# A change to a kernel

A Trainium2 kernel in raw Bass. Each change is traced through the code before it is run; then its result is given, and at the end why.

## The inputs

The reference program's inputs, by name, type and shape:

~~~text
x: float32 [2, 2048, 512]
cond_2048: float32 [2, 1024]
mask_BxSx1_fk1: float32 [2, 2048, 1]
L0_cond_ln_w: float32 [512]
L0_cond_ln_b: float32 [512]
L0_cond_Wq: float32 [512, 512]
L0_cond_bq: float32 [512]
L0_cond_Wk: float32 [512, 512]
L0_cond_bk: float32 [512]
L0_cond_Wv: float32 [512, 512]
L0_cond_bv: float32 [512]
L0_cond_W_emb: float32 [1024, 1024]
L0_cond_b_emb: float32 [1024]
L0_cond_ln2_w: float32 [512]
L0_cond_ln2_b: float32 [512]
L0_cond_W_out: float32 [512, 512]
L0_cond_b_out: float32 [512]
~~~

## The kernel

This version passes the check below. Parts that the changes do not touch are left out, as marked.

~~~python
from contextlib import ExitStack
import concourse.bass as bass
from concourse import mybir
F32 = mybir.dt.float32
F32R = mybir.dt.float32r
U32 = mybir.dt.uint32
I32 = mybir.dt.int32
ALU = mybir.AluOpType
ACT = mybir.ActivationFunctionType
AX_X = mybir.AxisListType.X
P = 128
EPS = 1e-5
# ... lines 13 to 15 left out
STAT_STEPS = 20
def cond_linear_attention(nc, x, cond, mask, ln_w, ln_b, wq, bq, wk, bk, wv, bv, w_emb, b_emb,
                          ln2_w, ln2_b, w_out, b_out, out):
    B, S, D = x.shape
    TE = cond.shape[1]
    DH = 64
    NB = D // P
    C = 4 * P
    NT = C // P
    NC = S // C
    NTE = TE // P
# ... lines 27 to 33 stand in the diff
    LNW, LNB, BK, LN2W, LN2B, BEMB = 0, NB, 2 * NB, 3 * NB, 4 * NB, 5 * NB
    COND = BEMB + 2 * NB
    ROWS = COND + B * NTE
    with ExitStack() as ctx:
        def sb(name, shape, dt=F32):
            return ctx.enter_context(nc.sbuf_tensor(name, shape, dt))
        def sem(name):
            return ctx.enter_context(nc.semaphore(name))
        ps = ctx.enter_context(nc.psum_tensor("ps", [P, 8, 512], F32))
        A, BB = 0, 4
        wk_hi, wk_lo = sb("wk_hi", [P, NB, D], F32R), sb("wk_lo", [P, NB, D], F32R)
        wq_hi, wq_lo = sb("wq_hi", [P, NB, D], F32R), sb("wq_lo", [P, NB, D], F32R)
        wo_hi, wo_lo = sb("wo_hi", [P, NB, D], F32R), sb("wo_lo", [P, NB, D], F32R)
        wv_sc = sb("wv_sc", [P, NB, D])
        bq_all, bv_all, bo_all = (sb(n, [P, D]) for n in ("bq_all", "bv_all", "bo_all"))
# ... lines 49 to 52 left out
        semb = sb("semb", [P, NTE, B])
        semb_t = sb("semb_t", [P, B * NTE])
        emb_cols = sb("emb_cols", [P, B, 2 * NB])
        ab = sb("ab", [P, B, 2, NB])
        x_in = sb("x_in", [P, NT, D])
        z = sb("z", [P, NT, D])
        z_hi, z_lo = sb("z_hi", [P, NT, D], F32R), sb("z_lo", [P, NT, D], F32R)
        zT_hi, zT_lo = sb("zT_hi", [P, NB, C], F32R), sb("zT_lo", [P, NB, C], F32R)
        mrow, pen = sb("mrow", [P, C]), sb("pen", [P, C])
        pen_bias = sb("pen_bias", [P, 2, C])
        kT = sb("kT", [P, 2, C])
        ekT = sb("ekT", [P, 2, C])
        ekTm = sb("ekTm", [P, NB, C])
        ek_hi, ek_lo = sb("ek_hi", [P, NT, D], F32R), sb("ek_lo", [P, NT, D], F32R)
        qs = sb("qs", [P, 2, D])
        qmax = sb("qmax", [P, 2, H])
        eq = sb("eq", [P, NC * NT, D])
        g_acc = sb("g_acc", [P, NB, D])
        att = sb("att", [P, NB, YW])
        kmax, kmax_new, nmax, dmax, alpha = (sb(n, [P, NB]) for n in ("kmax", "kmax_new", "nmax", "dmax", "alpha"))
        zs, zs_new = sb("zs", [P, 2, NB]), sb("zs_new", [P, 2, NB])
        rz = sb("rz", [P, NB])
        def stat_tiles(n):
            return {"raw": sb(n + "_raw", [P, NT, 6]), "mv": sb(n + "_mv", [P, NT, 2]),
                    "v": sb(n + "_v", [P, NT]), "bits": sb(n + "_bits", [P, NT], U32),
                    "y": sb(n + "_y", [P, NT], I32), "a": sb(n + "_a", [P, NT]),
                    "b": sb(n + "_b", [P, NT]), "r": sb(n + "_r", [P, NT]),
                    "shift": sb(n + "_shift", [P, NT])}
        xst, yst = stat_tiles("xst"), stat_tiles("yst")
# ... lines 82 to 97 stand in the diff
            k_ps k_max k_nmax k_exp k_masked k_shift k_saved k_alpha zs_step
            ek_ps ek_hi_ok ek_lo_ok g_ps g_ok q_ps q_sum q_max q_shift q_exp reset_ok
            rz_ok gT_ps gT_ok att_ps att_step
            eqT_ps eqT_ok y_ps y_rec y_ok ystat y_norm yn_ok ynT_ps u_ok th_ok h_ok h_hi_ok h_lo_ok
            o_ps o_ok res_b""".split()
# ... lines 103 to 108 stand in the diff
        @block.sync
        def _(sp):
            def load_x(i):
                sp.dma_start(x_in[:], x_tok[:, bass.ts(i, NT), :]).then_inc(s["x_ok"], 16)
            def load_mask(i):
# ... lines 114 to 122 stand in the diff
                sp.wait_ge(s["k_masked"], NB * i + NB)
                load_mask(i + 1)
# ... lines 125 to 129 left out
            for v, to in ((bq, bq_all), (bv, bv_all), (b_out, bo_all)):
                sp.dma_start(to[:], v.rearrange("(o d) -> o d", o=1).broadcast_to([P, D])).then_inc(s["bias_in"], 16)
            sp.dma_start(wo_raw, w_out.rearrange("(c p) n -> p c n", p=P)).then_inc(s["wo_in"], 16)
            for b in range(B):
                i0 = b * NC
# ... lines 135 to 146 stand in the diff
                for g in range(i0, i0 + NC):
                    for t in range(NT):
                        sp.wait_ge(s["o_ok"], NT * g + t + 1)
                        sp.dma_start(out_tok[:, NT * g + t, :], res[:, t, :]).then_inc(stored[t], 16)
                        if g + 1 < i0 + NC:
                            if t:
                                sp.wait_ge(stored[t - 1], 16 * g + 16)
                                load_res(g + 1, t - 1)
# ... lines 155 to 160 stand in the diff
        def _(act):
            def copy(o, i, done, scale=1.0):
                act.activation(o, i, ACT.Copy, scale=scale).then_inc(s[done], 1)
# ... lines 164 to 168 left out
            def normalise_x(i):
                act.wait_ge(s["x_norm"], i + 1)
                for t in range(NT):
                    act.activation(z[:, t, :], x_in[:, t, :], ACT.Identity, bias=xst["shift"][:, t:t + 1],
                                   scale=xst["r"][:, t:t + 1]).then_inc(s["z_ok"], 1)
# ... lines 174 to 203 left out
            def exp_q(i, c, t):
                act.wait_ge(s["q_shift"], NT * i + t + 1)
# ... lines 206 to 212 stand in the diff
                z_high(i)
                act.wait_ge(s["k_shift"], i + 1)
# ... lines 215 to 231 stand in the diff
                    copy(eqT[:, j, :], ps[:, BB + j, :], "eqT_ok")
# ... lines 233 to 239 stand in the diff
                for f in range(NB):
# ... lines 241 to 246 stand in the diff
                    act.activation(th[f], u[f], ACT.Tanh, scale=0.5).then_inc(s["th_ok"], 1)
            def h_high(g):
                for f in range(NB):
                    act.wait_ge(s["h_ok"], NB * g + f + 1)
                    copy(hT[g % 2][0][:, f, :], th[f], "h_hi_ok")
# ... lines 252 to 256 left out
            act.wait_ge(s["wq_in"], 16)
            for f in range(NB):
                copy(wq_hi[:, f, :], wq_raw[:, f, :], "wq_hi_ok", ln_weight(f))
            zT_high(0, BB)
# ... lines 261 to 267 stand in the diff
                    for f in range(NB):
                        copy(wo_hi[:, f, :], wo_raw[:, f, :], "wo_hi_ok", 0.5)
                    act.wait_ge(s["bias_ps"], 3)
# ... lines 271 to 297 stand in the diff
                if b + 1 < B:
                    zT_high(i0 + NC, A)
                    act.wait_ge(s["o_ps"], NT * (i0 + NC))
        @block.gpsimd
        def _(pool):
# ... lines 303 to 306 left out
            pool.wait_ge(s["bias_in"], 48)
            for b in range(B):
                with pool.Fori(b * NC, b * NC + NC) as i:
                    for t in range(NT):
# ... lines 311 to 335 stand in the diff
                here()
                link(dve.tensor_scalar(st["v"][:], st["mv"][:, :, 1], EPS, None, ALU.add))
                here()
                link(dve.tensor_scalar(st["bits"][:], st["v"][:].bitcast(U32), 1, None, ALU.logical_shift_right))
                here()
                link(dve.tensor_scalar(st["y"][:], st["bits"][:], -1.0, float(RSQRT_SEED), ALU.mult, ALU.add))
                root = st["y"][:].bitcast(F32)
                for k in range(3):
                    here()
                    link(dve.scalar_tensor_tensor(out=st["a"][:], in0=root, scalar=-0.5, in1=root, op0=ALU.mult, op1=ALU.mult))
                    here()
                    link(dve.tensor_tensor(st["b"][:], st["a"][:], st["v"][:], ALU.mult))
                    here()
                    link(dve.scalar_tensor_tensor(out=st["r"][:], in0=st["b"][:], scalar=1.5, in1=root, op0=ALU.add, op1=ALU.mult))
                    root = st["r"][:]
                here()
                dve.scalar_tensor_tensor(out=st["shift"][:], in0=st["mv"][:, :, 0], scalar=-1.0, in1=root,
                                         op0=ALU.mult, op1=ALU.mult).then_inc(s[done], 1)
# ... lines 354 to 360 stand in the diff
                    dve.wait_ge(s["penb_ok"], NB * i)
                dve.tensor_scalar(pen[:], mrow[:], 1.0, MASK_PENALTY, ALU.subtract, ALU.mult).then_inc(s["pen_ok"], 1)
            def zT_low(i, bank):
# ... lines 364 to 388 left out
            def g_phase(i):
                for j in range(NB):
                    dve.wait_ge(s["k_alpha"], i + 1)
# ... lines 392 to 413 stand in the diff
                dve.wait_ge(s["k_shift"], i + 1)
                dve.tensor_copy(kmax[:], kmax_new[:]).then_inc(s["k_saved"], 1)
                dve.wait_ge(s["k_alpha"], i + 1)
                dve.wait_ge(s["k_masked"], NB * i + NB)
# ... lines 418 to 433 stand in the diff
                    dve.wait_ge(s["g_ok"], NB * NC * b)
                    dve.wait_ge(s["k_saved"], NC * b)
                    dve.wait_ge(s["att_step"], 6 * b)
                    dve.wait_ge(s["embT_ps"], 1)
                dve.memset(kmax[:], -LEAST)
                dve.memset(zs[:], 0.0)
                dve.memset(g_acc[:], 0.0).then_inc(s["reset_ok"], 1)
                dve.wait_ge(s["reset_ok"], b + 1)
# ... lines 442 to 448 stand in the diff
                    for k, w in ((0, LN2W), (1, LN2B)):
                        dve.scalar_tensor_tensor(out=ab[:, b, k, :], in0=emb_cols[:, b, 0:NB], scalar=1.0,
                                                 in1=cols[:, w:w + NB], op0=ALU.add, op1=ALU.mult).then_inc(s["ab_step"], 1)
                    dve.wait_ge(s["ab_step"], 3 * b + 2)
                    dve.tensor_tensor(ab[:, b, 1, :], ab[:, b, 1, :], emb_cols[:, b, NB:2 * NB],
                                      ALU.add).then_inc(s["ab_step"], 1)
# ... lines 455 to 506 stand in the diff
            dve.memset(att[0:DH, :, P:P + 1], 1.0).then_inc(s["att0"], 1)
            dve.memset(att[DH:P, :, P + 1:P + 2], 1.0).then_inc(s["att0"], 1)
            dve.wait_ge(s["vec_ps"], 1)
            dve.tensor_copy(cols[:], ps[:, 0, 0:ROWS]).then_inc(s["cols_ok"], 1)
# ... lines 511 to 532 left out
            dve.tensor_tensor(bq_all[:], bq_all[:], ps[:, 2, :], ALU.add).then_inc(s["bq_ok"], 1)
            dve.tensor_tensor(bv_all[:], bv_all[:], ps[:, 0, :], ALU.add).then_inc(s["bq_ok"], 1)
            dve.wait_ge(s["bq_ok"], 2)
# ... lines 536 to 543 stand in the diff
                        dve.scalar_tensor_tensor(out=wo_lo[:, f, :], in0=wo_raw[:, f, :], scalar=0.5,
                                                 in1=wo_hi[:, f, :].bitcast(F32), op0=ALU.mult,
                                                 op1=ALU.subtract).then_inc(s["wo_lo_ok"], 1)
                    dve.wait_ge(s["sig_ok"], 1)
                    dve.scalar_tensor_tensor(out=semb_t[:], in0=semb_t[:], scalar=1.0, in1=cols[:, COND:ROWS],
                                             op0=ALU.add, op1=ALU.mult).then_inc(s["semb_step"], 1)
                    dve.wait_ge(s["semb_step"], 1)
# ... lines 551 to 585 stand in the diff
                pe.matmul(o, a[0], bb[0], start=start, stop=False)
                pe.matmul(o, a[0], bb[1], start=False, stop=False)
                return pe.matmul(o, a[1], bb[0], start=False, stop=stop)
            def turn(o, i):
                return pe.transpose(o, i, ident[0:i.shape[0], 0:i.shape[0]])
            def turn_z(i, bank, free):
                pe.wait_ge(s["z_ok"], NT * i + NT)
                for f in range(NB):
                    free(f)
                    for t in range(NT):
                        last = turn(blk(ps[:, bank + f, :], t), blk(z[:, t, :], f))
                    last.then_inc(s["zT_ps"], 1)
            def products_k(i, free):
                for j in range(NB):
                    free(j)
                    for f in range(NB):
                        if j == 0:
                            pe.wait_ge(s["zT_lo_ok"], NB * i + f + 1)
# ... lines 604 to 616 stand in the diff
                    for j in range(NB):
                        last = turn(blk(ps[:, A + t, :], j), blk(ekTm[:, j, :], t))
                    last.then_inc(s["ek_ps"], 1)
            def products_g(i):
                for t in range(NT):
                    pe.wait_ge(s["z_lo_ok"], NT * i + t + 1)
                    pe.wait_ge(s["ek_lo_ok"], NT * i + NT)
                    for j in range(NB):
                        last = split_product(ps[:, A + j, :], (blk(ek_hi[:, t, :], j), blk(ek_lo[:, t, :], j)),
# ... lines 626 to 628 left out
            def turn_q(g, free):
                pe.wait_ge(s["q_exp"], NT * g + NT)
                for j in range(NB):
                    free(j)
                    for t in range(NT):
                        last = turn(blk(ps[:, BB + j, :], t), blk(eq[:, (g % NC) * NT + t, :], j))
                    last.then_inc(s["eqT_ps"], 1)
            def products_y(g):
                pe.wait_ge(s["eqT_ok"], NB * g + NB)
                for t in range(NT):
                    if NT * g + t > 1:
                        pe.wait_ge(s["y_ok"], NT * g + t - 1)
                    for q in range(NB):
                        bank, at = A + 2 * (t % 2) + q // 2, (q % 2) * YS
                        last = pe.matmul(ps[:, bank, at:at + YW], blk(eqT[:, q, :], t), att[:, q, :], start=True, stop=True)
                    last.then_inc(s["y_ps"], 1)
            def turn_y(g, free):
                pe.wait_ge(s["yn_ok"], NT * g + NT)
# ... lines 647 to 653 stand in the diff
                    free(t)
                    for f in range(NB):
                        if t == 0:
                            pe.wait_ge(s["h_lo_ok"], NB * g + f + 1)
                        hi, lo = hT[g % 2]
                        last = split_product(ps[:, BB + t, :], (blk(hi[:, f, :], t), blk(lo[:, f, :], t)),
# ... lines 660 to 668 stand in the diff
            pe.wait_ge(s["ident_ok"], 1)
            pe.wait_ge(s["vec_in"], 7 * 16)
            turn(ps[:, 0, 0:ROWS], vec_rows[:]).then_inc(s["vec_ps"], 1)
            pe.wait_ge(s["lnb_ok"], NB)
            for bank, raw, got in ((1, wk_raw, "wk_in"), (2, wq_raw, "wq_in")):
                pe.wait_ge(s[got], 16)
                for f in range(NB):
                    last = pe.matmul(ps[:, bank, :], lnb_wide[:, f, :], raw[:, f, :], start=(f == 0), stop=(f == NB - 1))
                last.then_inc(s["bias_ps"], 1)
            pe.wait_ge(s["bk_row_ok"], 1)
            for j in range(NB):
                last = turn(blk(ps[:, 3, :], j), blk(bk_rows, j))
# ... lines 681 to 684 left out
            for f in range(NB):
                last = pe.matmul(ps[:, 0, :], lnb_wide[:, f, :], wv_raw[:, f, :], start=(f == 0), stop=(f == NB - 1))
            last.then_inc(s["bias_ps"], 1)
            pe.wait_ge(s["wk_lo_ok"], NB)
            for b in range(B):
                i0 = b * NC
# ... lines 691 to 697 stand in the diff
                turn_k(i0)
                with pe.Fori(1, NC - 1) as c:
# ... lines 700 to 762 stand in the diff
    "ln_w", "ln_b", "Wq", "bq", "Wk", "bk", "Wv", "bv", "W_emb", "b_emb", "ln2_w", "ln2_b", "W_out", "b_out")]
# ... lines 764 to 779 left out
~~~

## The check

Each version is built for the chip and then run in the instruction-level simulator with its race detector on. The run must end, and the outputs must be finite and agree with the reference within bounds. A version can fail by a data race, a semaphore race, a deadlock, NaN or inf, wrong values, a read of memory that it has not written, or a refusal by the build. The simulator fills memory that was never written with NaN and refuses most reads of bytes that still belong to an earlier tile. The race detector takes semaphore waits and drains, with what follows from them, as order. Queue order serves between TensorE's matmuls and transposes, except in the row-tile case below; on another engine it does not order a compute instruction's write after an earlier compute instruction's read, whatever the distance. It also counts as data races, when nothing orders them, two engines on one PSUM bank and 32-partition quadrant, reads included; two matmuls from different row tiles of one tiling mode into one bank and quadrant; and two Pool instructions in which different Q7 cores both read or both write the same 16 partitions, the cores being counted from each operand's start partition. A wait on an engine's compute instruction covers its earlier compute instructions. Most reads of SBUF or PSUM bytes last written under another tensor's name are refused, padding included.

## Change 1, to the kernel above

~~~diff
--- before.py
+++ after.py
@@ -27,7 +27,7 @@
     H = D // DH
     YW = P + 2
     YS = 2 * P
-    assert NT == 4 and NB == 4 and H == 8 and B == 2 and NC >= 4 and NTE == 8
+    assert NT == 4 and NB == 4 and H == 8 and B == 2 and NC == 4 and NTE == 8
     x_tok = x.rearrange("b (n p) d -> p (b n) d", p=P)
     out_tok = out.rearrange("b (n p) d -> p (b n) d", p=P)
     mask_row = mask.rearrange("b s o -> o (b s)")
@@ -82,16 +82,19 @@
         go = sb("go", [P, 1])
         res = sb("res", [P, NT, D])
         rec = sb("rec", [P, 2, H])
-        eqT, y, gT = z[:], ekTm[:], res[:]
+        eqT, gT = z[:], res[:]
+        y = [ekTm[:], x_in[:], ekTm[:], ekTm[:]]
         hT = [(ek_hi[:], ek_lo[:]), (z_hi[:], z_lo[:])]
         u = [kT[:, 0, :], kT[:, 1, :], qs[:, 0, :], qs[:, 1, :]]
         th = [ekT[:, 0, :], ekT[:, 1, :], pen_bias[:, 0, :], pen_bias[:, 1, :]]
-        wemb = u + th
+        wemb = [kT[:, 0, :], kT[:, 1, :], ekT[:, 0, :], ekT[:, 1, :], pen_bias[:, 0, :], pen_bias[:, 1, :]] + \
+            [x_in[:, t, :] for t in range(NT)]
+        NW = len(wemb)
         emb_rows = g_acc[0:B, 0:2, :].rearrange("b k d -> b (k d)")
         wk_raw, wq_raw, wv_raw, wo_raw = g_acc[:], ekTm[:], wv_sc[:], res[:]
         bk_rows = qs[:, 0, :]
         lnb_wide = qs[:, 1, :].rearrange("p (c d) -> p c d", c=NB)
-        names = """vec_in wk_in wq_in wv_in wo_in wemb_in bias_in ident0 ident_ok ones_ok vec_ps cols_ok
+        names = """vec_in wk_in wq_in wv_in wo_in bias_in ident0 ident_ok ones_ok vec_ps cols_ok
             lnb_ok bias_ps bk_row_ok bk_ps bk_ok bq_ok wk_hi_ok wq_hi_ok wv_ok wo_hi_ok wk_lo_ok wq_lo_ok wo_lo_ok
             sig_ok semb_step semb_ok emb_ps emb_ok embT_ps embc_ok ab_step att0
             x_ok mask_ok pen_ok penb_ok xstat x_norm z_ok zT_ps zT_hi_ok zT_lo_ok z_hi_ok z_lo_ok
@@ -103,6 +106,7 @@
         s = {n: sem(n) for n in names}
         res_in = [sem(f"res_in{t}") for t in range(NT)]
         stored = [sem(f"stored{t}") for t in range(NT)]
+        wemb_in = [sem(f"wemb_in{n}") for n in range(2 * NTE)]
         def blk(t, n):
             return t[:, n * P:(n + 1) * P]
         block = ctx.enter_context(nc.Block())
@@ -114,9 +118,10 @@
                 sp.dma_start(mrow[:], mask_row[0:1, bass.ts(i, C)].broadcast_to([P, C])).then_inc(s["mask_ok"], 16)
             def load_res(g, t):
                 sp.dma_start(res[:, t, :], x_tok[:, NT * g + t, :]).then_inc(res_in[t], 16)
-            def load_wemb(h):
-                for t in range(NTE):
-                    sp.dma_start(wemb[t], w_emb[t * P:(t + 1) * P, h * D:(h + 1) * D]).then_inc(s["wemb_in"], 16)
+            def load_wemb(first, end):
+                for n in range(first, end):
+                    h, t = n // NTE, n % NTE
+                    sp.dma_start(wemb[n % NW], w_emb[t * P:(t + 1) * P, h * D:(h + 1) * D]).then_inc(wemb_in[n], 16)
             def next_chunk(i):
                 sp.wait_ge(s["z_ok"], NT * i + NT)
                 load_x(i + 1)
@@ -135,12 +140,12 @@
                 with sp.Fori(0, NC - 1) as c:
                     next_chunk(i0 + c)
                 if b == 0:
-                    next_chunk(i0 + NC - 1)
-                    sp.wait_ge(s["k_exp"], NB * NC)
-                    sp.wait_ge(s["q_exp"], NT * NC)
-                    load_wemb(0)
+                    sp.wait_ge(s["k_masked"], NB * NC)
+                    sp.wait_ge(s["z_ok"], NT * NC)
+                    load_mask(NC)
+                    load_wemb(0, NW)
                     sp.wait_ge(s["emb_ps"], 1)
-                    load_wemb(1)
+                    load_wemb(NW, 2 * NTE)
                 sp.wait_ge(s["att_ps"], b + 1)
                 for t in range(NT):
                     load_res(i0, t)
@@ -155,6 +160,9 @@
                     if g + 1 < i0 + NC:
                         sp.wait_ge(stored[NT - 1], 16 * g + 16)
                         load_res(g + 1, NT - 1)
+                    if g == i0 and b + 1 < B:
+                        sp.wait_ge(s["ynT_ps"], NB * (g + 2))
+                        load_x(i0 + NC)
             for t in range(NT):
                 sp.wait_ge(stored[t], 16 * B * NC)
         @block.scalar
@@ -206,7 +214,11 @@
                 to = eq[:, c * NT + t, :] if isinstance(c, int) else \
                     eq[:, bass.ds(c * NT + t, 1), :].rearrange("p o d -> p (o d)")
                 act.activation(to, qs[:, t % 2, :], ACT.Exp).then_inc(s["q_exp"], 1)
-            def phase1(i, c, first, nxt):
+            def ek_high(i):
+                for t in range(NT):
+                    act.wait_ge(s["ek_ps"], NT * i + t + 1)
+                    copy(ek_hi[:, t, :], ps[:, A + t, :], "ek_hi_ok")
+            def phase1(i, c, first, last):
                 k_phase(i)
                 if not first:
                     act.wait_ge(s["g_ps"], NB * i)
@@ -215,17 +227,14 @@
                 act.activation(alpha[:], dmax[:], ACT.Exp).then_inc(s["k_alpha"], 1)
                 exp_q(i, c, 0)
                 exp_q(i, c, 1)
-                if nxt:
+                if not last:
                     act.wait_ge(s["z_hi_ok"], NT * i + NT)
                     act.wait_ge(s["z_lo_ok"], NT * i + NT)
                     normalise_x(i + 1)
-                exp_q(i, c, 2)
-                exp_q(i, c, 3)
-                if nxt:
+                    exp_q(i, c, 2)
+                    exp_q(i, c, 3)
                     zT_high(i + 1, BB)
-                for t in range(NT):
-                    act.wait_ge(s["ek_ps"], NT * i + t + 1)
-                    copy(ek_hi[:, t, :], ps[:, A + t, :], "ek_hi_ok")
+                ek_high(i)
             def turn_q(g):
                 for j in range(NB):
                     act.wait_ge(s["eqT_ps"], NB * g + j + 1)
@@ -233,7 +242,8 @@
             def normalise_y(g):
                 act.wait_ge(s["y_norm"], g + 1)
                 for t in range(NT):
-                    act.activation(y[:, t, :], y[:, t, :], ACT.Identity, bias=yst["shift"][:, t:t + 1],
+                    y_t = y[g % NC][:, t, :]
+                    act.activation(y_t, y_t, ACT.Identity, bias=yst["shift"][:, t:t + 1],
                                    scale=yst["r"][:, t:t + 1]).then_inc(s["yn_ok"], 1)
             def scale_shift(b, g):
                 act.wait_ge(s["ab_step"], 3 * B)
@@ -241,6 +251,7 @@
                     act.wait_ge(s["ynT_ps"], NB * g + f + 1)
                     act.activation(u[f], ps[:, BB + f, :], ACT.Identity, bias=ab[:, b, 1, f:f + 1],
                                    scale=ab[:, b, 0, f:f + 1]).then_inc(s["u_ok"], 1)
+                for f in range(NB):
                     act.wait_ge(s["u_ok"], NB * g + f + 1)
                     if g:
                         act.wait_ge(s["h_lo_ok"], NB * (g - 1) + f + 1)
@@ -261,7 +272,7 @@
             act.wait_ge(s["bk_ok"], 1)
             for b in range(B):
                 i0 = b * NC
-                phase1(i0, 0, True, True)
+                phase1(i0, 0, True, False)
                 if b == 0:
                     act.activation(semb_t[:], cols[:, COND:ROWS], ACT.Tanh, scale=0.5).then_inc(s["sig_ok"], 1)
                     act.wait_ge(s["wo_in"], 16)
@@ -271,27 +282,35 @@
                     for f in range(NB):
                         copy(wv_sc[:, f, :], wv_raw[:, f, :], "wv_ok", ln_weight(f))
                 with act.Fori(1, NC - 1) as c:
-                    phase1(i0 + c, c, False, True)
-                phase1(i0 + NC - 1, NC - 1, False, False)
+                    phase1(i0 + c, c, False, False)
+                phase1(i0 + NC - 1, NC - 1, False, True)
                 act.wait_ge(s["z_hi_ok"], NT * (i0 + NC))
                 act.wait_ge(s["z_lo_ok"], NT * (i0 + NC))
                 turn_q(i0)
+                exp_q(i0 + NC - 1, NC - 1, 2)
                 act.wait_ge(s["wo_lo_ok"], NB)
                 if b:
                     for t in range(NT):
                         act.wait_ge(stored[t], 16 * i0)
                 for f in range(NB):
-                    act.wait_ge(s["gT_ps"], b + 1)
+                    act.wait_ge(s["gT_ps"], NB * b + f + 1)
                     copy(gT[:, f, :], ps[:, BB + f, :], "gT_ok")
+                exp_q(i0 + NC - 1, NC - 1, 3)
+                act.wait_ge(s["y_ps"], NT * (i0 + 1))
                 turn_q(i0 + 1)
                 normalise_y(i0)
-                for g in range(i0, i0 + NC):
+                act.wait_ge(s["y_ps"], NT * (i0 + 2))
+                turn_q(i0 + 2)
+                scale_shift(b, i0)
+                act.wait_ge(s["y_ps"], NT * (i0 + 3))
+                turn_q(i0 + 3)
+                normalise_y(i0 + 1)
+                h_high(i0)
+                for g in range(i0 + 1, i0 + NC):
                     scale_shift(b, g)
-                    if g + 2 < i0 + NC:
-                        turn_q(g + 2)
-                    h_high(g)
                     if g + 1 < i0 + NC:
                         normalise_y(g + 1)
+                    h_high(g)
                     if g + 2 == i0 + NC and b + 1 < B:
                         act.wait_ge(s["y_ps"], NT * (i0 + NC))
                         normalise_x(i0 + NC)
@@ -311,25 +330,32 @@
                         pool.wait_ge(s["z_hi_ok"], NT * i + t + 1)
                         pool.tensor_tensor(z_lo[:, t, :], z[:, t, :], z_hi[:, t, :].bitcast(F32),
                                            ALU.subtract).then_inc(s["z_lo_ok"], 1)
-                with pool.Fori(b * NC, b * NC + NC) as g:
-                    for t in range(NT):
-                        pool.wait_ge(res_in[t], 16 * g + 16)
-                        pool.tensor_tensor(res[:, t, :], res[:, t, :], bo_all[:], ALU.add).then_inc(s["res_b"], 1)
+                with pool.Fori(b * (NC // 2), b * (NC // 2) + NC // 2) as pair:
+                    for k in range(2):
+                        g = 2 * pair + k
+                        for f in range(NB):
+                            pool.wait_ge(s["h_hi_ok"], NB * g + f + 1)
+                            pool.tensor_tensor(hT[k][1][:, f, :], th[f], hT[k][0][:, f, :].bitcast(F32),
+                                               ALU.subtract).then_inc(s["h_lo_ok"], 1)
+                        for t in range(NT):
+                            pool.wait_ge(res_in[t], 16 * g + 16)
+                            pool.tensor_tensor(res[:, t, :], res[:, t, :], bo_all[:], ALU.add).then_inc(s["res_b"], 1)
         @block.vector
         def _(dve):
             def carry():
                 dve.memset(go[:], 0.0)
-            def rsqrt_stats(src, st, step, base, done):
-                n = 0
+            def tile_stats(src, st, t, step):
+                dve.bn_stats(st["raw"][:, t, :], src[:, t, :]).then_inc(s[step], 1)
+            def finish_stats(st, step, base, done, between=lambda k: None):
+                n = NT
                 def link(ins):
                     nonlocal n
                     n += 1
                     ins.then_inc(s[step], 1)
                 def here():
+                    between(n - 2 * NT)
                     dve.wait_ge(s[step], base + n)
-                for t in range(NT):
-                    link(dve.bn_stats(st["raw"][:, t, :], src[:, t, :]))
-                here()
+                dve.wait_ge(s[step], base + NT)
                 carry()
                 for t in range(NT):
                     link(dve.bn_aggr(st["mv"][:, t, :], st["raw"][:, t, :]))
@@ -354,7 +380,9 @@
                 assert n == STAT_STEPS, n
             def x_stats(i):
                 dve.wait_ge(s["x_ok"], 16 * i + 16)
-                rsqrt_stats(x_in, xst, "xstat", STAT_STEPS * i, "x_norm")
+                for t in range(NT):
+                    tile_stats(x_in, xst, t, "xstat")
+                finish_stats(xst, "xstat", STAT_STEPS * i, "x_norm")
             def penalty(i):
                 dve.wait_ge(s["mask_ok"], 16 * i + 16)
                 if not isinstance(i, int) or i:
@@ -392,22 +420,28 @@
                     dve.wait_ge(s["g_ps"], NB * i + j + 1)
                     dve.scalar_tensor_tensor(out=g_acc[:, j, :], in0=g_acc[:, j, :], scalar=alpha[:, j:j + 1],
                                              in1=ps[:, A + j, :], op0=ALU.mult, op1=ALU.add).then_inc(s["g_ok"], 1)
-            def q_phase(i):
-                for t in range(NT):
-                    n = NT * i + t + 1
-                    dve.wait_ge(s["q_ps"], n)
-                    if t >= 2:
-                        dve.wait_ge(s["q_exp"], NT * i + t - 1)
-                    dve.tensor_tensor(qs[:, t % 2, :], ps[:, BB + t, :], bq_all[:], ALU.add).then_inc(s["q_sum"], 1)
-                    q_heads = qs[:, t % 2, :].rearrange("p (h d) -> p h d", h=H)
-                    dve.wait_ge(s["q_sum"], n)
-                    dve.tensor_reduce(qmax[:, t % 2, :], q_heads, AX_X, ALU.max).then_inc(s["q_max"], 1)
-                    dve.wait_ge(s["q_max"], n)
-                    dve.tensor_tensor(q_heads, q_heads, qmax[:, t % 2, :].unsqueeze(2).broadcast_to([P, H, DH]),
-                                      ALU.subtract).then_inc(s["q_shift"], 1)
-            def phase1(i, first, nxt, nxt2):
+            def q_tile(i, t, bank):
+                n = NT * i + t + 1
+                dve.wait_ge(s["q_ps"], n)
+                if t >= 2:
+                    dve.wait_ge(s["q_exp"], NT * i + t - 1)
+                dve.tensor_tensor(qs[:, t % 2, :], ps[:, bank, :], bq_all[:], ALU.add).then_inc(s["q_sum"], 1)
+                q_heads = qs[:, t % 2, :].rearrange("p (h d) -> p h d", h=H)
+                dve.wait_ge(s["q_sum"], n)
+                dve.tensor_reduce(qmax[:, t % 2, :], q_heads, AX_X, ALU.max).then_inc(s["q_max"], 1)
+                dve.wait_ge(s["q_max"], n)
+                dve.tensor_tensor(q_heads, q_heads, qmax[:, t % 2, :].unsqueeze(2).broadcast_to([P, H, DH]),
+                                  ALU.subtract).then_inc(s["q_shift"], 1)
+            def ek_low(i):
+                for t in range(NT):
+                    dve.wait_ge(s["ek_hi_ok"], NT * i + t + 1)
+                    dve.tensor_tensor(ek_lo[:, t, :], ps[:, A + t, :], ek_hi[:, t, :].bitcast(F32),
+                                      ALU.subtract).then_inc(s["ek_lo_ok"], 1)
+            def phase1(i, first, left):
                 k_phase(i)
-                if not first:
+                if first:
+                    x_stats(i + 1)
+                else:
                     g_phase(i - 1)
                 dve.wait_ge(s["k_max"], NB * i + NB)
                 dve.tensor_tensor(dmax[:], kmax[:], kmax_new[:], ALU.subtract).then_inc(s["k_shift"], 1)
@@ -418,16 +452,16 @@
                 dve.tensor_tensor(zs[:], zs[:], alpha[:].unsqueeze(1).broadcast_to([P, 2, NB]), ALU.mult).then_inc(s["zs_step"], 1)
                 dve.wait_ge(s["zs_step"], 2 * i + 1)
                 dve.tensor_tensor(zs[:], zs[:], zs_new[:], ALU.add).then_inc(s["zs_step"], 1)
-                q_phase(i)
-                if nxt:
+                q_tile(i, 0, BB)
+                q_tile(i, 1, BB + 1)
+                if left:
+                    q_tile(i, 2, BB + 2)
+                    q_tile(i, 3, BB + 3)
                     zT_low(i + 1, BB)
-                for t in range(NT):
-                    dve.wait_ge(s["ek_hi_ok"], NT * i + t + 1)
-                    dve.tensor_tensor(ek_lo[:, t, :], ps[:, A + t, :], ek_hi[:, t, :].bitcast(F32),
-                                      ALU.subtract).then_inc(s["ek_lo_ok"], 1)
-                if nxt:
+                ek_low(i)
+                if left:
                     penalty(i + 1)
-                if nxt2:
+                if left > 1:
                     x_stats(i + 2)
             def reset(b):
                 if b:
@@ -442,7 +476,7 @@
             def condition_scale():
                 dve.wait_ge(s["embT_ps"], 1)
                 for b in range(B):
-                    dve.tensor_tensor(emb_cols[:, b, :], ps[:, 1, 0:2 * B * NB].rearrange("p (c b) -> p b c", b=B)[:, b, :],
+                    dve.tensor_tensor(emb_cols[:, b, :], ps[:, BB + 3, 0:2 * B * NB].rearrange("p (c b) -> p b c", b=B)[:, b, :],
                                       cols[:, BEMB:BEMB + 2 * NB], ALU.add).then_inc(s["embc_ok"], 1)
                 dve.wait_ge(s["embc_ok"], B)
                 for b in range(B):
@@ -455,52 +489,48 @@
             def att_blocks(b):
                 dve.wait_ge(s["zs_step"], 2 * NC * (b + 1))
                 dve.reciprocal(rz[:], zs[:, 0, :]).then_inc(s["rz_ok"], 1)
+                rows = [slice(DH * h, DH * h + DH) for h in range(2)]
+                part = [pen[r, 0:NB * DH].rearrange("p (q d) -> p q d", q=NB) for r in rows]
+                def of_head(t, h):
+                    return t[rows[h], :].rearrange("p (q h d) -> p q h d", q=NB, h=2)[:, :, h, :]
+                for h, r in enumerate(rows):
+                    dve.tensor_tensor(part[h], of_head(bv_all, h), zs[r, 1, :].unsqueeze(2).broadcast_to([DH, NB, DH]),
+                                      ALU.mult).then_inc(s["att_step"], 1)
                 dve.wait_ge(s["rz_ok"], b + 1)
                 dve.wait_ge(s["att_ps"], b + 1)
+                dve.wait_ge(s["att_step"], 6 * b + 2)
                 for h in range(2):
-                    r = slice(DH * h, DH * h + DH)
-                    n = 6 * b + 3 * h
-                    part = pen[r, 0:NB * DH].rearrange("p (q d) -> p q d", q=NB)
-                    bv_h = bv_all[r, :].rearrange("p (q h d) -> p q h d", q=NB, h=2)[:, :, h, :]
-                    kv = ps[r, 1, :].rearrange("p (q h d) -> p q h d", q=NB, h=2)[:, :, h, :]
-                    dve.tensor_tensor(part, bv_h, zs[r, 1, :].unsqueeze(2).broadcast_to([DH, NB, DH]),
-                                      ALU.mult).then_inc(s["att_step"], 1)
-                    dve.wait_ge(s["att_step"], n + 1)
-                    dve.tensor_tensor(part, part, kv, ALU.add).then_inc(s["att_step"], 1)
-                    dve.wait_ge(s["att_step"], n + 2)
-                    dve.tensor_tensor(att[r, :, DH * h:DH * h + DH], part,
+                    dve.tensor_tensor(part[h], part[h], of_head(ps[:, A + 1, :], h), ALU.add).then_inc(s["att_step"], 1)
+                dve.wait_ge(s["att_step"], 6 * b + 4)
+                for h, r in enumerate(rows):
+                    dve.tensor_tensor(att[r, :, DH * h:DH * h + DH], part[h],
                                       rz[r, :].unsqueeze(2).broadcast_to([DH, NB, DH]), ALU.mult).then_inc(s["att_step"], 1)
-            def y_phase(g):
-                for t in range(NT):
-                    n = NT * g + t + 1
-                    tile = ps[:, A + 2 * (t % 2):A + 2 * (t % 2) + 2, :].rearrange("p k (q c) -> p (k q) c", c=YS)
-                    rec_t = rec[:, t % 2, :].rearrange("p (q h) -> p q h", h=2)
-                    dve.wait_ge(s["y_ps"], n)
-                    if n > 2:
-                        dve.wait_ge(s["y_ok"], n - 2)
-                    dve.reciprocal(rec_t, tile[:, :, P:YW]).then_inc(s["y_rec"], 1)
-                    dve.wait_ge(s["y_rec"], n)
-                    dve.tensor_tensor(y[:, t, :].rearrange("p (q h d) -> p q h d", q=NB, h=2),
-                                      tile[:, :, 0:P].rearrange("p q (h d) -> p q h d", h=2),
-                                      rec_t.unsqueeze(3).broadcast_to([P, NB, 2, DH]), ALU.mult).then_inc(s["y_ok"], 1)
-            def y_stats(g):
-                dve.wait_ge(s["y_ok"], NT * g + NT)
-                rsqrt_stats(y, yst, "ystat", STAT_STEPS * g, "y_norm")
+            def y_tile(g, t):
+                n = NT * g + t + 1
+                tile = ps[:, A + 2 * (t % 2):A + 2 * (t % 2) + 2, :].rearrange("p k (q c) -> p (k q) c", c=YS)
+                rec_t = rec[:, t % 2, :].rearrange("p (q h) -> p q h", h=2)
+                dve.wait_ge(s["y_ps"], n)
+                if n > 2:
+                    dve.wait_ge(s["y_ok"], n - 2)
+                dve.reciprocal(rec_t, tile[:, :, P:YW]).then_inc(s["y_rec"], 1)
+                dve.wait_ge(s["y_rec"], n)
+                dve.tensor_tensor(y[g % NC][:, t, :].rearrange("p (q h d) -> p q h d", q=NB, h=2),
+                                  tile[:, :, 0:P].rearrange("p q (h d) -> p q h d", h=2),
+                                  rec_t.unsqueeze(3).broadcast_to([P, NB, 2, DH]), ALU.mult).then_inc(s["y_ok"], 1)
+            def y_tile_stats(g, t):
+                dve.wait_ge(s["y_ok"], NT * g + t + 1)
+                tile_stats(y[g % NC], yst, t, "ystat")
+            def y_finish(g, between=lambda k: None):
+                finish_stats(yst, "ystat", STAT_STEPS * g, "y_norm", between)
             def silu(g):
                 for f in range(NB):
                     dve.wait_ge(s["th_ok"], NB * g + f + 1)
                     dve.scalar_tensor_tensor(out=th[f], in0=th[f], scalar=1.0, in1=u[f],
                                              op0=ALU.add, op1=ALU.mult).then_inc(s["h_ok"], 1)
-            def h_low(g):
-                for f in range(NB):
-                    dve.wait_ge(s["h_hi_ok"], NB * g + f + 1)
-                    dve.tensor_tensor(hT[g % 2][1][:, f, :], th[f], hT[g % 2][0][:, f, :].bitcast(F32),
-                                      ALU.subtract).then_inc(s["h_lo_ok"], 1)
-            def out_phase(g):
-                for t in range(NT):
-                    dve.wait_ge(s["o_ps"], NT * g + t + 1)
-                    dve.wait_ge(s["res_b"], NT * g + t + 1)
-                    dve.tensor_tensor(res[:, t, :], ps[:, BB + t, :], res[:, t, :], ALU.add).then_inc(s["o_ok"], 1)
+            def out_tile(g, t):
+                dve.wait_ge(s["o_ps"], NT * g + t + 1)
+                dve.wait_ge(s["res_b"], NT * g + t + 1)
+                dve.tensor_tensor(res[:, t, :], ps[:, BB + t, :], res[:, t, :], ALU.add).then_inc(s["o_ok"], 1)
             dve.memset(ones[:], 1.0).then_inc(s["ones_ok"], 1)
             dve.memset(att[:], 0.0).then_inc(s["att0"], 1)
             dve.wait_ge(s["att0"], 1)
@@ -536,8 +566,7 @@
             for b in range(B):
                 i0 = b * NC
                 reset(b)
-                x_stats(i0 + 1)
-                phase1(i0, True, True, True)
+                phase1(i0, True, 2)
                 if b == 0:
                     for f in range(NB):
                         dve.wait_ge(s["wo_hi_ok"], f + 1)
@@ -551,35 +580,58 @@
                     dve.tensor_scalar(semb[:], semb_t[:].rearrange("p (b t) -> p t b", b=B), 0.5, None,
                                       ALU.mult).then_inc(s["semb_ok"], 1)
                 with dve.Fori(1, NC - 2) as c:
-                    phase1(i0 + c, False, True, True)
-                phase1(i0 + NC - 2, False, True, False)
-                phase1(i0 + NC - 1, False, False, False)
+                    phase1(i0 + c, False, 2)
+                phase1(i0 + NC - 2, False, 1)
+                phase1(i0 + NC - 1, False, 0)
                 g_phase(i0 + NC - 1)
+                q_tile(i0 + NC - 1, 2, BB + 3)
                 if b == 0:
                     dve.wait_ge(s["emb_ps"], 1)
-                    dve.tensor_copy(emb_rows[:, 0:D], ps[0:B, 0, :]).then_inc(s["emb_ok"], 1)
+                    dve.tensor_copy(emb_rows[:, 0:D], ps[0:B, A, :]).then_inc(s["emb_ok"], 1)
+                q_tile(i0 + NC - 1, 3, A + 3)
                 att_blocks(b)
-                y_phase(i0)
-                y_stats(i0)
-                if b == 0:
+                def every_third(k, do):
+                    if k % 3 == 0 and k // 3 < NT:
+                        do(k // 3)
+                for t in range(NT):
+                    y_tile(i0, t)
+                    y_tile_stats(i0, t)
+                if b == 0:
+                    y_finish(i0)
                     dve.wait_ge(s["emb_ps"], 2)
-                    dve.tensor_copy(emb_rows[:, D:2 * D], ps[0:B, 0, :]).then_inc(s["emb_ok"], 1)
+                    dve.tensor_copy(emb_rows[:, D:2 * D], ps[0:B, A, :]).then_inc(s["emb_ok"], 1)
+                    for t in range(NT):
+                        y_tile(i0 + 1, t)
                     condition_scale()
-                for g in range(i0, i0 + NC):
-                    if g + 1 < i0 + NC:
-                        y_phase(g + 1)
-                    silu(g)
-                    h_low(g)
-                    if g + 1 < i0 + NC:
-                        y_stats(g + 1)
-                    if g > i0:
-                        out_phase(g - 1)
-                    if b + 1 < B and g == i0 + NC - 2:
-                        x_stats(i0 + NC)
+                else:
+                    y_finish(i0, lambda k: every_third(k, lambda t: y_tile(i0 + 1, t)))
+                for t in range(NT):
+                    y_tile_stats(i0 + 1, t)
+                y_finish(i0 + 1, lambda k: every_third(k, lambda t: y_tile(i0 + 2, t)))
+                silu(i0)
+                for t in range(NT):
+                    y_tile_stats(i0 + 2, t)
+                y_finish(i0 + 2)
+                silu(i0 + 1)
+                for t in range(NT):
+                    out_tile(i0, t)
+                for t in range(NT):
+                    y_tile(i0 + 3, t)
+                    y_tile_stats(i0 + 3, t)
+                y_finish(i0 + 3)
+                silu(i0 + 2)
+                for t in range(NT):
+                    out_tile(i0 + 1, t)
+                if b + 1 < B:
+                    x_stats(i0 + NC)
+                for t in range(NT):
+                    out_tile(i0 + 2, t)
+                silu(i0 + 3)
                 if b + 1 < B:
                     penalty(i0 + NC)
                     zT_low(i0 + NC, A)
-                out_phase(i0 + NC - 1)
+                for t in range(NT):
+                    out_tile(i0 + 3, t)
         @block.tensor
         def _(pe):
             def split_product(o, a, bb, start, stop):
@@ -604,13 +656,15 @@
                         last = split_product(ps[:, BB + j, :], (blk(wk_hi[:, f, :], j), blk(wk_lo[:, f, :], j)),
                                              (zT_hi[:, f, :], zT_lo[:, f, :]), f == 0, f == NB - 1)
                     last.then_inc(s["k_ps"], 1)
-            def products_q(i):
+            def products_q(i, t, bank):
+                for f in range(NB):
+                    last = split_product(ps[:, bank, :], (blk(zT_hi[:, f, :], t), blk(zT_lo[:, f, :], t)),
+                                         (wq_hi[:, f, :], wq_lo[:, f, :]), f == 0, f == NB - 1)
+                last.then_inc(s["q_ps"], 1)
+            def products_all_q(i):
                 for t in range(NT):
                     pe.wait_ge(s["k_max"], NB * i + t + 1)
-                    for f in range(NB):
-                        last = split_product(ps[:, BB + t, :], (blk(zT_hi[:, f, :], t), blk(zT_lo[:, f, :], t)),
-                                             (wq_hi[:, f, :], wq_lo[:, f, :]), f == 0, f == NB - 1)
-                    last.then_inc(s["q_ps"], 1)
+                    products_q(i, t, BB + t)
             def turn_k(i):
                 pe.wait_ge(s["k_masked"], NB * i + NB)
                 for t in range(NT):
@@ -647,7 +701,7 @@
                 for f in range(NB):
                     free(f)
                     for t in range(NT):
-                        last = turn(blk(ps[:, BB + f, :], t), blk(y[:, t, :], f))
+                        last = turn(blk(ps[:, BB + f, :], t), blk(y[g % NC][:, t, :], f))
                     last.then_inc(s["ynT_ps"], 1)
             def products_out(g, free):
                 for t in range(NT):
@@ -660,9 +714,10 @@
                                              (wo_hi[:, f, :], wo_lo[:, f, :]), f == 0, f == NB - 1)
                     last.then_inc(s["o_ps"], 1)
             def condition(h, bank):
-                pe.wait_ge(s["wemb_in"], 16 * NTE * (h + 1))
                 for t in range(NTE):
-                    last = pe.matmul(ps[0:B, bank, :], semb[:, t, :], wemb[t], start=(t == 0), stop=(t == NTE - 1))
+                    n = NTE * h + t
+                    pe.wait_ge(wemb_in[n], 16)
+                    last = pe.matmul(ps[0:B, bank, :], semb[:, t, :], wemb[n % NW], start=(t == 0), stop=(t == NTE - 1))
                 last.then_inc(s["emb_ps"], 1)
             def ready(name, n):
                 return lambda k: pe.wait_ge(s[name], n + k)
@@ -691,7 +746,7 @@
                 products_k(i0, ready("o_ok", NT * (i0 - 1) + 1) if b else lambda j: None)
                 if b == 0:
                     pe.wait_ge(s["wq_lo_ok"], NB)
-                products_q(i0)
+                products_all_q(i0)
                 turn_z(i0 + 1, BB, ready("q_sum", NT * i0 + 1))
                 if b == 0:
                     pe.wait_ge(s["bq_ok"], 2)
@@ -700,63 +755,70 @@
                     i = i0 + c
                     products_k(i, lambda j: None)
                     products_g(i - 1)
-                    products_q(i)
+                    products_all_q(i)
                     pe.wait_ge(s["g_ok"], NB * i)
                     turn_z(i + 1, BB, ready("q_sum", NT * i + 1))
                     turn_k(i)
                 i = i0 + NC - 1
                 products_k(i, lambda j: None)
                 products_g(i - 1)
-                products_q(i)
+                for t in range(2):
+                    pe.wait_ge(s["k_max"], NB * i + t + 1)
+                    products_q(i, t, BB + t)
                 pe.wait_ge(s["g_ok"], NB * i)
                 turn_k(i)
-                pe.wait_ge(s["z_lo_ok"], NT * (i + 1))
-                turn_q(i0, ready("q_sum", NT * i + 1))
+                pe.wait_ge(s["k_max"], NB * i + NB)
+                turn_q(i0, lambda j: pe.wait_ge(s["q_sum"], NT * i + j + 1) if j < 2 else None)
                 products_g(i)
                 pe.wait_ge(s["eqT_ok"], NB * i0 + NB)
-                for j in range(NB):
-                    pe.wait_ge(s["g_ok"], NB * i + j + 1)
-                    for f in range(NB):
+                products_q(i, 2, BB + 3)
+                pe.wait_ge(s["g_ok"], NB * i + NB)
+                for f in range(NB):
+                    if f == NB - 1:
+                        pe.wait_ge(s["q_sum"], NT * i + 3)
+                    for j in range(NB):
                         last = turn(blk(ps[:, BB + f, :], j), blk(g_acc[:, j, :], f))
-                last.then_inc(s["gT_ps"], 1)
+                    last.then_inc(s["gT_ps"], 1)
                 if b == 0:
                     pe.wait_ge(s["semb_ok"], 1)
-                    condition(0, 0)
+                    condition(0, A)
                     pe.wait_ge(s["wv_ok"], NB)
+                products_q(i, 3, A + 3)
                 pe.wait_ge(s["gT_ok"], NB * b + NB)
                 for q in range(NB):
                     for f in range(NB):
-                        last = pe.matmul(blk(ps[:, 1, :], q), blk(gT[:, f, :], q), blk(wv_sc[:, f, :], q),
+                        last = pe.matmul(blk(ps[:, A + 1, :], q), blk(gT[:, f, :], q), blk(wv_sc[:, f, :], q),
                                          start=(f == 0), stop=(f == NB - 1))
                 last.then_inc(s["att_ps"], 1)
+                turn_q(i0 + 1, lambda j: None)
                 if b == 0:
                     pe.wait_ge(s["emb_ok"], 1)
+                pe.wait_ge(s["q_sum"], NT * i + NT)
                 pe.wait_ge(s["att_step"], 6 * b + 6)
                 products_y(i0)
-                turn_q(i0 + 1, lambda j: None)
                 if b == 0:
                     pe.wait_ge(s["y_ok"], NT)
-                    condition(1, 0)
+                    condition(1, A)
                     pe.wait_ge(s["emb_ok"], 2)
+                products_y(i0 + 1)
+                if b == 0:
                     for k in range(2 * NB):
-                        last = turn(ps[:, 1, B * k:B * k + B], blk(emb_rows, k))
+                        last = turn(ps[:, BB + 3, B * k:B * k + B], blk(emb_rows, k))
                     last.then_inc(s["embT_ps"], 1)
-                for g in range(i0, i0 + NC):
-                    if g < i0 + 2:
-                        turn_y(g, ready("eqT_ok", NB * (g + 1) + 1))
-                    else:
-                        turn_y(g, ready("o_ok", NT * (g - 2) + 1))
-                    if g + 1 < i0 + NC:
-                        if g == 0:
-                            pe.wait_ge(s["ab_step"], 3 * B)
-                        products_y(g + 1)
-                    if g + 2 < i0 + NC:
-                        turn_q(g + 2, ready("u_ok", NB * g + 1))
-                    if g > i0:
-                        products_out(g - 1, ready("eqT_ok", NB * (g + 2) + 1) if g + 2 < i0 + NC else
-                                     ready("u_ok", NB * g + 1))
+                    turn_q(i0 + 2, lambda j: pe.wait_ge(s["embc_ok"], B) if j == 3 else None)
+                else:
+                    turn_q(i0 + 2, lambda j: None)
+                turn_y(i0, ready("eqT_ok", NB * (i0 + 2) + 1))
+                products_y(i0 + 2)
+                turn_q(i0 + 3, ready("u_ok", NB * i0 + 1))
+                turn_y(i0 + 1, ready("eqT_ok", NB * (i0 + 3) + 1))
+                products_out(i0, ready("u_ok", NB * (i0 + 1) + 1))
+                turn_y(i0 + 2, ready("o_ok", NT * i0 + 1))
+                products_y(i0 + 3)
+                products_out(i0 + 1, ready("u_ok", NB * (i0 + 2) + 1))
+                turn_y(i0 + 3, ready("o_ok", NT * (i0 + 1) + 1))
+                products_out(i0 + 2, ready("u_ok", NB * (i0 + 3) + 1))
                 if b + 1 < B:
-                    pe.wait_ge(s["y_ok"], NT * (i0 + NC))
                     turn_z(i0 + NC, A, lambda f: None)
                 products_out(i0 + NC - 1, ready("o_ok", NT * (i0 + NC - 2) + 1))
 _INS = ["x", "cond_2048", "mask_BxSx1_fk1"] + ["L0_cond_" + n for n in (
~~~

### Trace

1. Hunks in order.
   - The assert now needs NC == 4.
   - `y` alternates ekTm, x_in, ekTm, ekTm. `wemb` has ten slots: kT, ekT, pen_bias and four in x_in. `wemb_in` becomes sixteen semaphores.
   - SP: the loads are gated on k_masked and z_ok, and load_x(i0+NC) moves into the output loop.
   - ACT: exp_q t=2,3 of the last chunk move later, gT_ps counts per bank, and the phase-2 order is written out.
   - Pool: takes over the h_lo subtraction, two chunks a trip.
   - DVE: the statistics are split into tile_stats and finish_stats with a `between` hook. q_tile takes a bank, att_blocks is reordered, and phase 2 is unrolled.
   - PE: products_q takes a tile and bank, `condition` uses bank A, the embedding turn uses bank 7, and phase 2 is unrolled.

2. wemb slots. n=0..7 use slots 0..7, n=8,9 use slots 8,9, and n=10..15 use slots 0..5. Does slot reuse overwrite unread weights? The second load waits `emb_ps` >= 1, the end of condition(0), which read slots 0..7. Slots 8,9 are untouched by it. The first load waits z_ok 16, so x_in has been read by ACT. k_masked 16 stands after the exp and max of kT; the lines of k_phase are left out. Each load has its own semaphore, so no count mixes. Closed.

3. x_in as y[1]. DVE y_tile(1,t) waits y_ps for chunk 1. PE issues products_y(1) after condition(1,A), which read slots 8,9, and after emb_ok 2. load_x(4) waits `ynT_ps` 8, the end of turn_y(1), which itself waits yn_ok. The readers are done.

4. PSUM, last chunk (i=3, b=0).
   - q0 and q1 go to banks 4 and 5 after k_max. turn_q(0) waits q_sum 13 and 14 for j=0,1, and k_max 16 covers banks 6,7.
   - products_q(3,2,7) follows eqT_ok 4. The gT turns take banks 4,5,6, and bank 7 waits q_sum 15.
   - condition(0) uses bank 0 after g_ok 16. q3 uses bank 3, and att uses bank 1.
   - products_y(0) waits emb_ok 1, q_sum 16 and att_step 6, which free banks 0, 3 and 1.
   - The embedding turn into bank 7 follows eqT_ok 8, and turn_q(2) at j=3 waits embc_ok 2.

   No two engines share a bank unordered here.

5. att_blocks. att_step runs 2, 4, 6 per batch against waits 6b+2, 6b+4 and 6b+6. `part` lives in pen rows 0..63 and 64..127, and each operand pair keeps its start partition. The counts agree.

6. finish_stats counts. n starts at 4 and the aggregates make 8. `here` fires with k = 0 (v), 1 (bits), 2 (y), 3..11 (three rounds), and 12 (shift), so n ends at 20 = STAT_STEPS. every_third runs t=0..3 at k=0,3,6,9. Does bn_aggr of the next chunk overwrite mv before the previous final operation has read it? The wait on base+4 is on bn_stats instructions issued after that final operation, and it covers them. Closed for DVE's own reads.

7. ACT also reads the results: normalise_y(g) uses `bias=yst["shift"][:, t:t + 1]` and `scale=yst["r"][:, t:t + 1]`. There is one set of these for all chunks, so each finish_stats must follow the previous normalise_y. Chunk by chunk:
   - y_finish(1) after normalise_y(0): y_tile(2,0) runs at k=0 and waits y_ps 9. PE issues products_y(2) after turn_y(0), which waits yn_ok 4. The first r write is at k=5. Ordered.
   - y_finish(3) after normalise_y(2): y_tile(3,t) waits y_ps 13 and up. products_y(3) follows turn_y(2), which waits yn_ok 12. Ordered.
   - y_finish(2) after normalise_y(1): DVE issues `y_finish(i0 + 1, ...)`, `silu(i0)`, four y_tile_stats(2,t), then `y_finish(i0 + 2)` with no `between`.

8. What does DVE wait for in that last stretch? silu(0) waits th_ok 1..4. y_tile_stats(2,t) waits y_ok 9..12, DVE's own increments, already made inside y_finish(1). finish_stats waits only ystat. The last PE result that DVE took is y_ps 12, from products_y(2), and that covers turn_y(0) with yn_ok 4 and no more.

9. ACT's order is `scale_shift(b, i0)` (the th_ok 1..4 increments), a wait on y_ps 12, `turn_q(i0 + 3)`, `normalise_y(i0 + 1)`, `h_high(i0)`. So th_ok 4 comes before all of normalise_y(1). The reads of r and shift by yn_ok 5..8 lie after every ACT instruction that DVE has seen.

10. Does another path close it? Before the change, DVE's h_low waited h_hi_ok, and ACT ran normalise_y(g) ahead of scale_shift(g), so silu(g) covered the read before y_stats(g+1). Now h_low is on Pool and y_finish(2) runs before silu(1), the first DVE wait that would cover normalise_y(1). The printed finish_stats body has no yn_ok wait. DVE therefore writes `st["r"]` at k=5, 8, 11 and `st["shift"]` at k=12 with nothing ordering them after ACT's reads for chunk 1. The Trainium skill's architecture page says the engines run in parallel and synchronise only through semaphores, so nothing implicit orders them. It happens in both batches.

11. Remaining places.
   - ACT's u[2], u[3] (qs) after exp_q 2,3: ACT's eqT_ok of chunk 1, waited by PE before ynT_ps, covers them.
   - eqT in z: each turn_q after the first waits y_ps of the prior chunk.
   - Pool h_lo: h_hi_ok arrives in chunk order, parity k equals g % 2, and scale_shift(g) waits h_lo_ok of g-1.
   - Cycle check: out_tile(0) needs h_lo(0) and res_b(0). Pool reaches both before h_lo(1), and silu(1) needs only h_lo(0). turn_y(2) waits o_ok of chunk 0, which DVE gives before y_tile(3). No cycle appears.

12. Weighing. Operands, counts and PSUM banks hold, and no deadlock was found. The unordered pair on yst["r"] and yst["shift"], with DVE finishing chunk i0+2 against ACT normalising chunk i0+1, exists on every schedule for a detector that goes by semaphores. Values could also suffer by timing, but the race would be met first. The forecast is a data race in SBUF.

Verdict before the run: it fails with a data race (chance of passing: 5 in 100).

### Result

The version failed with a data race.

~~~text
RaceCondition: Single-core race (core 0)
WRITE(yst_r) without proper synchronization with prior op READ(yst_r) which is Activation instruction #170, but this WRITE is only synchronized with Activation instructions through #165.
Prior Instruction I-598 : ACT Activation wait:S[y_norm]>=2 out=[dt.float32@x_in_set:[[2048, 128], [1, 512]]] in=[dt.float32@x_in_set:[[2048, 128], [1, 512]], dt.float32@yst_shift_set:[[4, 128], [1, 1]], dt.float32@yst_r_set:[[4, 128], [1, 1]], 0] func=ActivationFunctionType.Identity  update:S[yn_ok]++1
Current Instruction I-2146 : DVE TensorScalarPtr wait:S[ystat]>=53 out=[dt.float32@yst_r_set:[[4, 128], [1, 4]]] in=[dt.float32@yst_b_set:[[4, 128], [1, 4]], 1.5, dt.float32@yst_y_set:[[4, 128], [1, 4]]] op0=AluOpType.add reverse0=False op1=AluOpType.mult reverse1=False apply_transpose=False is_tensor_scalar_addr=False is_scalar_tensor_tensor=True is_tensor_tensor_scan=False negate_second_output=False  update:S[ystat]++1
~~~

## Trying a fix

Steps 7 to 10 found this. The READ, waiting `y_norm` >= 2, is `normalise_y(i0 + 1)`; the WRITE's `ystat` >= 53 is 40 + 13, the first `st["r"]` of `y_finish(i0 + 2)`. DVE must await ACT's `yn_ok` there; a wait in `y_finish` covers every chunk.

~~~diff
--- before.py
+++ after.py
@@ -522,4 +522,6 @@
                 tile_stats(y[g % NC], yst, t, "ystat")
             def y_finish(g, between=lambda k: None):
+                if g:
+                    dve.wait_ge(s["yn_ok"], NT * g)
                 finish_stats(yst, "ystat", STAT_STEPS * g, "y_norm", between)
             def silu(g):
~~~

`yn_ok` at NT * g means that every earlier chunk has been normalised, so neither `r` nor `shift` is rewritten under a read. The new risk is a deadlock: `normalise_y(i0 + 1)` needs `y_norm` 2, `y_ps` 12 and `turn_q(i0 + 3)`, all fed by DVE work issued before the wait. The other chunks look alike. No later increment races, since it needs the next `y_norm`. A second fault behind the first remains possible. Chance of passing: 77 in 100.

The patched version passed the check.

The pass confirms the cause and the absence of a second fault in the check; the patched version was not run on a chip. The wait cures the race. It gives up overlapping the start of chunk 2's `finish_stats` with chunk 1's normalisation, since it stands ahead of `bn_aggr`, while the first shared write is `st["r"]` at k=5. "DVE must await ACT's `yn_ok` there" is too strong: `silu(i0 + 1)` placed before `y_finish(i0 + 2)` would order it too.

## Why change 1 failed

The deciding rule is the check's: across engines, semaphore waits and drains, with what follows from them, are the order. The Trainium skill's architecture page agrees that engines synchronise only through semaphores. Before the change `silu(g)` and `h_low(g)` stood ahead of `y_stats(g+1)`, and their waits on ACT covered `normalise_y(g)`. A chip is exposed too: if DVE gets ahead, part or all of chunk 1 can be normalised with chunk 2's shift or with its scale, finished or not.

The trace in hindsight. The forecast was right. Steps 7 to 10 decided it: they singled out chunk 2's finish against chunk 1's normalisation, and recounting the waits gives `y_ps` 12, `yn_ok` 4 and `th_ok` 4 as stated. Step 10 rightly names the old protection. Step 7's "each finish_stats must follow the previous normalise_y" asks too much: only its writes of `r` and `shift`, from k=5 on, must follow those reads. Step 2 rested partly on the left-out lines of `k_phase`. The trace named no second fault, and the pass of the patched version leaves none showing in the check for the PSUM banks, `wemb` slots, counts and cycles closed in steps 2 to 6 and 11.

To carry over. When a reordering lets one engine rewrite a shared tile earlier, find for every rewrite what orders it after the other engine's reads of the previous values, directly or through other waits, since the wait that used to cover them may now come later.
